# A change to a kernel

A Trainium2 kernel in raw Bass for eight cores. Each change is traced through the code before it is run; then its result is given, and at the end why.

## The inputs

From the reference program:

~~~python
kernel_name = 'mk_conv_preact_d2_conv_nhwc256_b5a441'
_drawn_inputs = setup_inputs
def setup_inputs(seed: int = 0):
    np.random.seed(seed)
    _w = jnp.asarray
    def _rec_inputs():
        import jax
        import jax.numpy as jnp
        _gk = jax.random.key(seed)
        x = -8.268e-05 + 0.9999 * jax.random.normal(jax.random.fold_in(_gk, 1), (16, 112, 112, 256), jnp.float32)
        return x
    x = _rec_inputs()
    def _L0_conv_setup():
        import jax, jax.numpy as jnp
        import numpy as np
        @jax.custom_vjp
        def ste_sign(x):
            return jnp.where(x >= 0, jnp.ones((), x.dtype), -jnp.ones((), x.dtype))
        def _ste_fwd(x):
            return (ste_sign(x), x)
        def _ste_bwd(x, g):
            return (g * (jnp.abs(x) <= 1).astype(g.dtype),)
        ste_sign.defvjp(_ste_fwd, _ste_bwd)
        key = jax.random.key(seed)
        k1, k2 = jax.random.split(key)
        x = jax.random.normal(k1, (16, 112, 112, 256), dtype=jnp.float32)
        kernel = jax.random.normal(k2, (3, 3, 256, 1), dtype=jnp.float32) * 0.1
        return {'x': x, 'kernel': kernel}
    _L0_conv_all = _L0_conv_setup()
    _L0_conv_in = {k: v for k, v in _L0_conv_all.items() if k in ('kernel', )}
    del _L0_conv_all
    def _L1_conv_setup():
        import jax, jax.numpy as jnp
        import numpy as np
        @jax.custom_vjp
        def ste_sign(x):
            return jnp.where(x >= 0, jnp.ones((), x.dtype), -jnp.ones((), x.dtype))
        def _ste_fwd(x):
            return (ste_sign(x), x)
        def _ste_bwd(x, g):
            return (g * (jnp.abs(x) <= 1).astype(g.dtype),)
        ste_sign.defvjp(_ste_fwd, _ste_bwd)
        key = jax.random.key(seed)
        k1, k2 = jax.random.split(key)
        x = jax.random.normal(k1, (16, 112, 112, 256), dtype=jnp.float32)
        kernel = jax.random.normal(k2, (3, 3, 256, 1), dtype=jnp.float32) * 0.1
        return {'x': x, 'kernel': kernel}
    _L1_conv_all = _L1_conv_setup()
    _L1_conv_in = {k: v for k, v in _L1_conv_all.items() if k in ('kernel', )}
    del _L1_conv_all
    return {
        "x": x,
        "L0_conv_kernel": _L0_conv_in["kernel"],
        "L1_conv_kernel": _L1_conv_in["kernel"],
    }
def setup_inputs(seed=0):
    import zlib
    import numpy as np
    out = dict(_drawn_inputs(seed))
    spreads = {}
    factors = {}
    for name, (base, spread) in spreads.items():
        noise = np.random.default_rng([zlib.crc32(name.encode()), seed]).standard_normal(out[name].shape)
        drawn = base * np.exp(spread * noise) if base else spread * noise
        out[name] = jnp.asarray(drawn.astype(out[name].dtype))
    for name, factor in factors.items():
        out[name] = (out[name] * factor).astype(out[name].dtype)
    return out
~~~

## The kernel

This version passes the check below.

~~~python
from contextlib import ExitStack
import numpy as np
import concourse.bass as bass
from concourse import mybir
from concourse.bass_utils import run_bass_kernel_spmd
ALU = mybir.AluOpType
ACT = mybir.ActivationFunctionType
AXES = mybir.AxisListType
F32 = mybir.dt.float32
BF16 = mybir.dt.bfloat16
FP8 = mybir.dt.float8e4
U32 = mybir.dt.uint32
BYTE = mybir.dt.uint8
NCORES = 8
N, H, W, C = 16, 112, 112, 256
GROUP = 8
CC = C // NCORES
GROUPS = CC // GROUP
ITEMS = GROUPS * N
LAYERS = 2
TAPS = 3
M = 128
PITCH = H + 1
BAND_ROW = TAPS * PITCH
LAYER_BANDS = GROUP * BAND_ROW
GROUP_BANDS = LAYERS * LAYER_BANDS
FIRST_BANDS = LAYER_BANDS + M - PITCH
REGION = GROUP_BANDS + M - PITCH + 1
ROW_W = M + REGION
BAND_RING = 2
COPIES = 28
PAIR = 2
PAIRS = ITEMS // PAIR
GROUP_PAIRS = N // PAIR
BUFFERS = 15
FETCHED = 8
SLOTS = 2
SLOT_PITCH = 256
MEAN1_AT = PAIR * W
MEANS0_AT = MEAN1_AT + PAIR
HALVES = 2
HALF = GROUP // HALVES
BANK_CHANNELS = 512 // SLOT_PITCH
MEANS_CHANNEL = GROUP - BANK_CHANNELS
PARTS = tuple(range(c, c + BANK_CHANNELS) for c in range(0, GROUP, BANK_CHANNELS))
PLACE_AHEAD, STORE_ROWS_AHEAD = 5, 4
FIRST_LOAD_BANDS_PAIR = 2
WARM_UP = (26, 6, 5)
LAST_WARM_UP = 4
WARM_W = 512
RING = 2
SUMS = 8
CONSTANTS = 11
FIRST_ONES = 5
DVE_SUMMED = (1, 3, 5)
EDGE_SUMS, NEXT_SUMS = 3, 4
FIRST_FILLS = 4
AVERAGERS = 2
GAPS = 3
DMA = 16
STEEP = 2.0 ** 120
def twice(half_word):
    return float(np.array([half_word << 16 | half_word], np.uint32).view(np.float32)[0])
def sign_conv_kernel(nc, x, k, out):
    band_rows = nc.dram_tensor("band_rows", [COPIES, GROUPS, ROW_W], BYTE, kind="Internal").ap()
    with ExitStack() as ctx:
        def sb(name, shape, dt):
            return ctx.enter_context(nc.sbuf_tensor(name, shape, dt))
        def sem(name):
            return ctx.enter_context(nc.semaphore(name))
        pairs = sb("pairs", [H, BUFFERS, GROUP, PAIR, W], F32)
        bands = sb("bands", [H + 1, BAND_RING, REGION], FP8)
        signs = [sb(f"signs{layer}", [H + 1, RING, GROUP, PAIR, W + 2], BF16) for layer in range(LAYERS)]
        unread = [sb(f"unread{layer}", [H, RING, GROUP, W], BF16) for layer in range(LAYERS)]
        pair_sums = sb("pair_sums", [H, SUMS, 2 * PAIR], F32)
        means = sb("means", [H, SLOTS, PAIR], F32)
        conv_sums = sb("conv_sums", [H, SUMS, PAIR], F32)
        compared = sb("compared", [H, GROUP, W], BF16)
        steep = sb("steep", [H, GROUP, W], BF16)
        averager = sb("averager", [H, H], F32)
        minus_averager = sb("minus_averager", [H, H], F32)
        idle = sb("idle", [H, WARM_W], BF16)
        probe = sb("probe", [H, 1], BF16)
        row_taps = sb("row_taps", [COPIES, GROUPS, GROUP, LAYERS, TAPS, TAPS], F32)
        rows = sb("rows", [COPIES, ROW_W], FP8)
        first_tap_sums = sb("first_tap_sums", [1, 3, GROUP, LAYERS, TAPS], F32)
        first_sums = sb("first_sums", [1, LAYERS, GROUP, TAPS, PITCH], FP8)
        last_half_sums = sb("last_half_sums", [H, PAIR], F32)
        taps = sb("taps", [LAYERS * CC, TAPS, TAPS], F32)
        tap_sums = sb("tap_sums", [LAYERS * CC, 3, TAPS], F32)
        sum_rows = sb("sum_rows", [LAYERS * CC, BAND_ROW + 1], FP8)
        slots = ctx.enter_context(nc.psum_tensor("slots", [M, SLOTS, GROUP, SLOT_PITCH], F32))
        idle_set = sem("idle_set")
        rows_cleared = sem("rows_cleared")
        constants_set = sem("constants_set")
        first_tap_sums_ready = sem("first_tap_sums_ready")
        first_sums_set = sem("first_sums_set")
        first_sums0_filled = sem("first_sums0_filled")
        row_taps_loaded = sem("row_taps_loaded")
        row_taps_signed = sem("row_taps_signed")
        taps_placed = sem("taps_placed")
        taps_loaded = sem("taps_loaded")
        taps_signed = sem("taps_signed")
        tap_sums_ready = sem("tap_sums_ready")
        sum_rows_ready = sem("sum_rows_ready")
        rows_stored = sem("rows_stored")
        layer1_loaded = sem("layer1_loaded")
        bands_loaded = [sem(f"bands_loaded{g}") for g in range(GROUPS)]
        loaded = [sem(f"loaded{b}") for b in range(BUFFERS)]
        stored = [sem(f"stored{b}") for b in range(BUFFERS)]
        image_sum_ready = sem("image_sum_ready")
        dve_sum_ready = sem("dve_sum_ready")
        conv_sum_ready = sem("conv_sum_ready")
        own_mean0_ready = sem("own_mean0_ready")
        last_half_total_ready = sem("last_half_total_ready")
        totals_ready = sem("totals_ready")
        means_ready = sem("means_ready")
        means_taken = sem("means_taken")
        compared_ready = sem("compared_ready")
        steep_ready = sem("steep_ready")
        first_sign0_ready = sem("first_sign0_ready")
        sign0_ready = sem("sign0_ready")
        conv0_ready = sem("conv0_ready")
        last_half_ready = sem("last_half_ready")
        sign1_ready = sem("sign1_ready")
        conv1_ready = sem("conv1_ready")
        added = sem("added")
        def pair(p):
            return pairs[:, p % BUFFERS, :, :, :]
        def item(i):
            return pairs[:, i // PAIR % BUFFERS, :, i % PAIR, :]
        def channels_of(half):
            return slice(half * HALF, (half + 1) * HALF)
        def slot_of(i):
            j = i % PAIR
            return slots[0:H, i // PAIR % SLOTS, :, j * W:(j + 1) * W]
        def means1_and_carried(p):
            return slots[0:H, p % SLOTS, MEANS_CHANNEL, MEAN1_AT:MEANS0_AT + PAIR]
        def means1(p):
            return slots[0:H, p % SLOTS, MEANS_CHANNEL, MEAN1_AT:MEANS0_AT]
        def carried(p):
            return slots[0:H, p % SLOTS, MEANS_CHANNEL, MEANS0_AT:MEANS0_AT + PAIR]
        def minus_mean1(i):
            at = MEAN1_AT + i % PAIR
            return slots[0:H, i // PAIR % SLOTS, MEANS_CHANNEL, at:at + 1]
        def own_mean0(i):
            return slots[0:H, i // PAIR, i % PAIR * BANK_CHANNELS, MEANS0_AT:MEANS0_AT + 1]
        def minus_mean0(i):
            at = i % PAIR
            return means[:, i // PAIR % SLOTS, at:at + 1]
        def image_sums(p):
            return pair_sums[:, (p - SLOTS) % SUMS, PAIR:2 * PAIR]
        def image_sum(i):
            return image_sums(i // PAIR)[:, i % PAIR:i % PAIR + 1]
        def sign_of(layer, i, channels):
            return signs[layer][0:H, i // PAIR % RING, channels, i % PAIR, 1:W + 1]
        def act_summed(i):
            return sum(1 for before in range(i + 1) if before not in DVE_SUMMED)
        def pieces(p):
            return {PAIRS - 1: GROUP // BANK_CHANNELS, PAIRS - 2: HALVES}.get(p, 1)
        def place_pair(g):
            return GROUP_PAIRS * (g - 1) - PLACE_AHEAD
        def store_rows_pair(g):
            return GROUP_PAIRS * (g - 1) - STORE_ROWS_AHEAD
        def load_bands_pair(g):
            return GROUP_PAIRS * (g - 1) if g >= BAND_RING else FIRST_LOAD_BANDS_PAIR
        def place_taps(g):
            row = rows[:, M:M + GROUP_BANDS].rearrange("r (l c d t) -> r l c d t", l=LAYERS, d=TAPS, t=PITCH)
            for dy in range(TAPS):
                nc.vector.tensor_scalar(row[:, :, :, :, TAPS - 1 - dy],
                                        row_taps[:, g, :, :, dy, :].rearrange("r c l d -> r l c d"),
                                        -4.0, None, ALU.mult, saturate=False).then_inc(taps_placed, 1)
        def store_rows(queue, g):
            queue.wait_ge(taps_placed, TAPS * (g + 1))
            queue.dma_start(band_rows[:, g, :], rows[:, :].bitcast(BYTE)).then_inc(rows_stored, DMA)
        def load_bands(queue, g, first, end, signal, partitions=range(0, H, COPIES)):
            for h in partitions:
                src = bass.AP(band_rows.tensor, g * ROW_W + M + 1 - h + first,
                              [[GROUPS * ROW_W - 1, COPIES], [1, end - first]])
                queue.dma_start(bands[h:h + COPIES, g % BAND_RING, first:end].bitcast(BYTE), src).then_inc(signal, DMA)
        def load_first_sums(queue, first, end, signal):
            flat = first_sums[:, :, :, :, :].rearrange("p l c d t -> p (l c d t)")
            queue.dma_start(bands[H:H + 1, 0, first:end].bitcast(BYTE), flat[:, first:end].bitcast(BYTE)).then_inc(signal, DMA)
        def load_sums(queue, g):
            for layer in range(LAYERS):
                channel = layer * CC + g * GROUP
                where = bands[H:H + 1, g % BAND_RING, layer * LAYER_BANDS:(layer + 1) * LAYER_BANDS]
                queue.dma_start(where.bitcast(BYTE).rearrange("p (c t) -> p c t", c=GROUP),
                                sum_rows[channel:channel + GROUP, 0:BAND_ROW].bitcast(BYTE)
                                ).then_inc(bands_loaded[g], DMA)
        block = ctx.enter_context(nc.Block())
        @block.sync
        def _(sp):
            def load(p):
                if p >= BUFFERS:
                    sp.wait_ge(stored[p % BUFFERS], p // BUFFERS * DMA)
                sp.dma_start(pair(p), x[p]).then_inc(loaded[p % BUFFERS], DMA)
            def store(p, channels):
                sp.dma_start(out[p, :, channels, :, :], pair(p)[:, channels, :, :]).then_inc(stored[p % BUFFERS], DMA)
            sp.dma_start(row_taps[:, :, :, :, :, :].rearrange("r g c l a b -> r (g c l a b)"),
                         bass.AP(k.tensor, 0, [[0, COPIES], [1, CC * LAYERS * TAPS * TAPS]])
                         ).then_inc(row_taps_loaded, DMA)
            load(0)
            sp.wait_ge(constants_set, GAPS)
            sp.wait_ge(rows_stored, DMA)
            load_bands(sp, 0, 0, FIRST_BANDS, bands_loaded[0], range(0, H // 2, COPIES))
            sp.wait_ge(first_sums_set, NEXT_SUMS)
            sp.wait_ge(first_sums0_filled, 1)
            load_first_sums(sp, 0, FIRST_BANDS, bands_loaded[0])
            load(1)
            load(2)
            load_bands(sp, 0, FIRST_BANDS, REGION - 1, layer1_loaded)
            sp.wait_ge(first_sums_set, NEXT_SUMS + 1)
            load_first_sums(sp, FIRST_BANDS, GROUP_BANDS, layer1_loaded)
            for p in range(3, FETCHED):
                load(p)
            store_rows(sp, 1)
            for p in range(PAIRS):
                if p + FETCHED < PAIRS:
                    load(p + FETCHED)
                for piece in range(pieces(p)):
                    size = GROUP // pieces(p)
                    sp.wait_ge(added, len(PARTS) * p + len(PARTS) // pieces(p) * (piece + 1))
                    store(p, slice(piece * size, (piece + 1) * size))
                for g in range(1, GROUPS):
                    if g >= BAND_RING and p == store_rows_pair(g):
                        store_rows(sp, g)
                    if p == load_bands_pair(g):
                        sp.wait_ge(rows_stored, DMA * (g + 1))
                        if g >= BAND_RING:
                            sp.wait_ge(conv1_ready, len(PARTS) * GROUP_PAIRS * (g - 1))
                        load_bands(sp, g, 0, REGION - 1, bands_loaded[g])
                        load_sums(sp, g)
            for b in range(BUFFERS):
                sp.wait_ge(stored[b], sum(pieces(p) for p in range(PAIRS) if p % BUFFERS == b) * DMA)
        @block.gpsimd
        def _(pool):
            mean = 1.0 / (H * W * GROUP)
            fills = [(averager[:, :], mean), (minus_averager[:, :], -mean),
                     (bands[96:H + 1, :, GROUP_BANDS:].bitcast(F32), 0.0),
                     (signs[0][96:H + 1, 1, :, :, :].bitcast(F32), twice(0xBF80))]
            fills += [(signs[0][96:H + 1, 0, :, :, :].bitcast(F32), twice(0xBF80))]
            fills += [(signs[1][96:H + 1, r, :, :, :].bitcast(F32), twice(0x3F80)) for r in range(RING)]
            fills += [(signs[layer][0:H, :, :, :, edge:edge + 1], beside)
                      for layer, beside in enumerate((-0.5, 0.5)) for edge in (0, W + 1)]
            for count, (where, value) in enumerate(fills):
                if count == FIRST_FILLS:
                    pool.wait_ge(taps_placed, TAPS)
                    pool.wait_ge(first_sums_set, EDGE_SUMS)
                if count:
                    pool.wait_ge(constants_set, count)
                nc.gpsimd.memset(where, value).then_inc(constants_set, 1)
            def clip0(i):
                nc.gpsimd.tensor_scalar(sign_of(0, i, slice(0, GROUP)), (compared if i % PAIR else steep)[:, :, :],
                                        0.0, -1.0, ALU.min, ALU.max).then_inc(sign0_ready, 1)
            def total(p):
                pool.wait_ge(conv_sum_ready, PAIR * (p + 1))
                if p >= SUMS:
                    pool.wait_ge(means_ready, p - SUMS + 1)
                where, first = pair_sums[:, p % SUMS, 0:PAIR], conv_sums[:, p % SUMS, :]
                if p == PAIRS - 1:
                    nc.gpsimd.tensor_tensor(where, image_sums(p), last_half_sums[:, :], ALU.add
                                            ).then_inc(last_half_total_ready, 1)
                    pool.wait_ge(last_half_total_ready, 1)
                    pool.wait_ge(conv_sum_ready, PAIR * (p + 1) + PAIR)
                    nc.gpsimd.tensor_tensor(where, where, first, ALU.add).then_inc(totals_ready, 1)
                else:
                    nc.gpsimd.tensor_tensor(where, image_sums(p), first, ALU.add).then_inc(totals_ready, 1)
            total(0)
            for p in range(PAIRS - 1):
                if p + SLOTS < PAIRS:
                    even, odd = (p + SLOTS) * PAIR, (p + SLOTS) * PAIR + 1
                    pool.wait_ge(means_taken, p + 1)
                    if p:
                        pool.wait_ge(sign0_ready, PAIR * p)
                    nc.gpsimd.tensor_scalar(steep[:, :, :], item(even), minus_mean0(even), STEEP,
                                            ALU.add, ALU.mult).then_inc(steep_ready, 1)
                    pool.wait_ge(conv0_ready, p + 1)
                    pool.wait_ge(steep_ready, p + 1)
                    clip0(even)
                    pool.wait_ge(compared_ready, p + 1)
                    clip0(odd)
                total(p + 1)
        @block.scalar
        def _(act):
            def sum_image(i):
                p = i // PAIR
                if i % PAIR == 0:
                    act.wait_ge(loaded[p % BUFFERS], (p // BUFFERS + 1) * DMA)
                if p >= SUMS:
                    act.wait_ge(totals_ready, p - SUMS + 1)
                count = act_summed(i) - 1
                if count >= RING:
                    act.wait_ge(image_sum_ready, count - RING + 1)
                nc.scalar.activation(unread[0][:, count % RING, :, :], item(i), ACT.Copy, scale=-1.0,
                                     accum_out=image_sum(i)).then_inc(image_sum_ready, 1)
            def sum_conv(i):
                p = i // PAIR
                act.wait_ge(conv0_ready, p + 1)
                if p >= SUMS:
                    act.wait_ge(totals_ready, p - SUMS + 1)
                if i >= RING:
                    act.wait_ge(conv_sum_ready, i - RING + 1)
                nc.scalar.activation(unread[1][:, i % RING, :, :], slot_of(i), ACT.Copy,
                                     accum_out=conv_sums[:, p % SUMS, i % PAIR:i % PAIR + 1]).then_inc(conv_sum_ready, 1)
            def sum_last_conv():
                p = PAIRS - 1
                act.wait_ge(totals_ready, p - SUMS + 1)
                for half in range(HALVES):
                    if half:
                        act.wait_ge(conv0_ready, p + 1)
                    else:
                        act.wait_ge(last_half_ready, 1)
                    channels = channels_of(half)
                    for j in range(PAIR):
                        sums = conv_sums[:, p % SUMS, j:j + 1] if half else last_half_sums[:, j:j + 1]
                        act.wait_ge(conv_sum_ready, (p + half) * PAIR + j - RING + 1)
                        nc.scalar.activation(unread[1][:, j, channels, :], slot_of(p * PAIR + j)[:, channels, :], ACT.Copy,
                                             accum_out=sums).then_inc(conv_sum_ready, 1)
            def compare(i):
                p = i // PAIR - SLOTS
                act.wait_ge(means_taken, p + 1)
                if p:
                    act.wait_ge(sign0_ready, PAIR * p)
                nc.scalar.activation(compared[:, :, :], item(i), ACT.Sign, bias=minus_mean0(i)).then_inc(compared_ready, 1)
            for layer in range(LAYERS):
                act.dma_start(taps[layer * CC:(layer + 1) * CC, :, :], k[:, layer, :, :]).then_inc(taps_loaded, DMA)
            act.wait_ge(idle_set, 1)
            nc.scalar.activation(probe[:, :], idle[:, 0:1], ACT.Sign)
            store_rows(act, 0)
            act.wait_ge(first_tap_sums_ready, 3)
            nc.scalar.activation(first_sums[:, 0, :, :, 1:H - 1],
                                 first_tap_sums[:, 2, :, 0, :].unsqueeze(3).broadcast_to([1, GROUP, TAPS, H - 2]),
                                 ACT.Copy, scale=2.0, saturate=False).then_inc(first_sums0_filled, 1)
            act.wait_ge(constants_set, GAPS)
            act.wait_ge(rows_stored, DMA)
            load_bands(act, 0, 0, FIRST_BANDS, bands_loaded[0], range(H // 2, H, COPIES))
            for i in range(SLOTS * PAIR):
                if i not in DVE_SUMMED:
                    sum_image(i)
            def sum_images(first, end):
                for i in range(first, min(end, ITEMS)):
                    if i not in DVE_SUMMED:
                        sum_image(i)
            summed = SLOTS * PAIR
            for p in range(PAIRS):
                if p == PAIRS - 1:
                    sum_last_conv()
                else:
                    for j in range(PAIR):
                        sum_conv(p * PAIR + j)
                sum_images(summed, summed + PAIR)
                summed += PAIR
                if p + SLOTS < PAIRS:
                    compare((p + SLOTS) * PAIR + 1)
                if p == 1:
                    sum_images(summed, summed + PAIR)
                    summed += PAIR
        @block.vector
        def _(dve):
            nc.vector.memset(idle[:, :].bitcast(U32), 0).then_inc(idle_set, 1)
            nc.vector.memset(rows[:, :].bitcast(U32), 0).then_inc(rows_cleared, 1)
            dve.wait_ge(row_taps_loaded, DMA)
            nc.vector.tensor_scalar(row_taps[:, 0, :, :, :, :], row_taps[:, 0, :, :, :, :], 0.0, 0.5, ALU.is_ge, ALU.subtract
                                    ).then_inc(row_taps_signed, 1)
            dve.wait_ge(rows_cleared, 1)
            dve.wait_ge(row_taps_signed, 1)
            place_taps(0)
            own_taps = row_taps[0:1, 0, :, :, :, :]
            upper, lower, whole = (first_tap_sums[:, s, :, :, :] for s in range(3))
            nc.vector.tensor_tensor(upper, own_taps[:, :, :, 0, :], own_taps[:, :, :, 1, :], ALU.add
                                    ).then_inc(first_tap_sums_ready, 1)
            nc.vector.tensor_tensor(lower, own_taps[:, :, :, 1, :], own_taps[:, :, :, 2, :], ALU.add
                                    ).then_inc(first_tap_sums_ready, 1)
            dve.wait_ge(first_tap_sums_ready, 2)
            nc.vector.tensor_tensor(whole, upper, own_taps[:, :, :, 2, :], ALU.add).then_inc(first_tap_sums_ready, 1)
            by_channel = first_sums[:, :, :, :, :].rearrange("p l c d t -> p c l d t")
            nc.vector.tensor_scalar(by_channel[:, :, :, :, 0], lower, 2.0, None, ALU.mult,
                                    saturate=False).then_inc(first_sums_set, 1)
            for column in (H - 1, H):
                nc.vector.tensor_scalar(by_channel[:, :, :, :, column], upper, 2.0, None, ALU.mult,
                                        saturate=False).then_inc(first_sums_set, 1)
            dve.wait_ge(first_tap_sums_ready, 3)
            for first, end in ((0, 1), (1, GROUP)):
                nc.vector.tensor_scalar(first_sums[:, 1, first:end, :, 1:H - 1],
                                        whole[:, first:end, 1, :].unsqueeze(3).broadcast_to([1, end - first, TAPS, H - 2]),
                                        2.0, None, ALU.mult, saturate=False).then_inc(first_sums_set, 1)
            def sum_image(i):
                dve.wait_ge(loaded[i // PAIR], DMA)
                nc.vector.tensor_reduce(image_sum(i), item(i), AXES.XY, ALU.add, negate=True).then_inc(dve_sum_ready, 1)
            def sign0(i):
                dve.wait_ge(own_mean0_ready, i + 1)
                nc.vector.tensor_scalar(sign_of(0, i, slice(0, GROUP)), item(i), own_mean0(i), 1.0,
                                        ALU.is_ge, ALU.subtract).then_inc(first_sign0_ready, 1)
            sum_image(1)
            dve.wait_ge(constants_set, FIRST_ONES)
            sign0(0)
            sign0(1)
            dve.wait_ge(taps_loaded, LAYERS * DMA)
            nc.vector.tensor_scalar(taps[:, :, :], taps[:, :, :], 0.0, 0.5,
                                    ALU.is_ge, ALU.subtract).then_inc(taps_signed, 1)
            dve.wait_ge(taps_signed, 1)
            upper, lower, whole = (tap_sums[:, s, :] for s in range(3))
            nc.vector.tensor_tensor(upper, taps[:, 0, :], taps[:, 1, :], ALU.add).then_inc(tap_sums_ready, 1)
            nc.vector.tensor_tensor(lower, taps[:, 1, :], taps[:, 2, :], ALU.add).then_inc(tap_sums_ready, 1)
            dve.wait_ge(tap_sums_ready, 2)
            nc.vector.tensor_tensor(whole, upper, taps[:, 2, :], ALU.add).then_inc(tap_sums_ready, 1)
            dve.wait_ge(tap_sums_ready, 3)
            sums = sum_rows[:, 0:BAND_ROW].rearrange("c (d t) -> c d t", d=TAPS)
            nc.vector.tensor_scalar(sums, whole.unsqueeze(2).broadcast_to([LAYERS * CC, TAPS, PITCH]),
                                    2.0, None, ALU.mult, saturate=False).then_inc(sum_rows_ready, 1)
            dve.wait_ge(sum_rows_ready, 1)
            nc.vector.tensor_scalar(sums[:, :, 0], lower, 2.0, None, ALU.mult,
                                    saturate=False).then_inc(sum_rows_ready, 1)
            nc.vector.tensor_scalar(sums[:, :, H - 1], upper, 2.0, None, ALU.mult,
                                    saturate=False).then_inc(sum_rows_ready, 1)
            nc.vector.tensor_scalar(row_taps[:, 1:, :, :, :, :], row_taps[:, 1:, :, :, :, :], 0.0, 0.5, ALU.is_ge, ALU.subtract
                                    ).then_inc(row_taps_signed, 1)
            dve.wait_ge(row_taps_signed, 2)
            dve.wait_ge(rows_stored, DMA)
            place_taps(1)
            sum_image(3)
            sign0(2)
            sign0(3)
            sum_image(5)
            def take_means(p):
                dve.wait_ge(means_ready, p + 1)
                if p + SLOTS < PAIRS:
                    nc.vector.tensor_copy(means[:, p % SLOTS, :], carried(p)).then_inc(means_taken, 1)
            def bit1(p, half):
                if p >= RING:
                    dve.wait_ge(conv1_ready, len(PARTS) * (p - RING + 1))
                channels = channels_of(half)
                for i in range(p * PAIR, (p + 1) * PAIR):
                    nc.vector.scalar_tensor_tensor(sign_of(1, i, channels), slot_of(i)[:, channels, :], minus_mean1(i),
                                                   item(i)[:, channels, :], ALU.subtract, ALU.is_le).then_inc(sign1_ready, 1)
            def add(p, part):
                dve.wait_ge(conv1_ready, len(PARTS) * p + part + 1)
                channels = slice(PARTS[part].start, PARTS[part].stop)
                where = pair(p)[:, channels, :, :]
                taken = slots[0:H, p % SLOTS, channels, 0:PAIR * W].rearrange("h c (j w) -> h c j w", j=PAIR)
                nc.vector.tensor_tensor(where, where, taken, ALU.subtract).then_inc(added, 1)
            for p in range(PAIRS):
                take_means(p)
                for half in range(HALVES):
                    bit1(p, half)
                kept = len(PARTS) // HALVES
                if p == PAIRS - 1:
                    for part in range(len(PARTS) - kept, len(PARTS)):
                        add(p - 1, part)
                for part in range(len(PARTS) - kept if p == PAIRS - 2 else len(PARTS)):
                    add(p, part)
                for g in range(BAND_RING, GROUPS):
                    if p == place_pair(g):
                        dve.wait_ge(rows_stored, DMA * g)
                        place_taps(g)
        @block.tensor
        def _(pe):
            def warm_up(count):
                for _ in range(count):
                    nc.tensor.matmul(slots[:, SLOTS - 1, GROUP - BANK_CHANNELS:GROUP, :].rearrange("m c w -> m (c w)"),
                                     idle[:, 0:M], idle[:, :], start=True, stop=True, skip_group_check=True)
            def keep_warm(slot, count):
                for _ in range(count):
                    nc.tensor.matmul(slots[:, slot, 0:BANK_CHANNELS, 0:PAIR * W], idle[:, 0:M],
                                     idle[:, 0:BANK_CHANNELS * PAIR * W].rearrange("h (c w) -> h c w", c=BANK_CHANNELS),
                                     start=False, stop=True, skip_group_check=True)
            def bring_own_mean0(i):
                if i in DVE_SUMMED:
                    pe.wait_ge(dve_sum_ready, DVE_SUMMED.index(i) + 1)
                else:
                    pe.wait_ge(image_sum_ready, act_summed(i))
                nc.tensor.matmul(own_mean0(i), minus_averager[:, :], image_sum(i),
                                 start=True, stop=True, skip_group_check=True).then_inc(own_mean0_ready, 1)
            def bring_means(p):
                pe.wait_ge(totals_ready, p + 1)
                if p + SLOTS < PAIRS:
                    pe.wait_ge(image_sum_ready, act_summed((p + SLOTS + 1) * PAIR - 1))
                    if p == 0:
                        pe.wait_ge(dve_sum_ready, len(DVE_SUMMED))
                    where, what = means1_and_carried(p), pair_sums[:, p % SUMS, :]
                else:
                    where, what = means1(p), pair_sums[:, p % SUMS, 0:PAIR]
                nc.tensor.matmul(where, averager[:, :], what,
                                 start=False, stop=True, skip_group_check=True).then_inc(means_ready, 1)
            def conv(layer, p, part):
                g = p // GROUP_PAIRS
                channels = PARTS[part]
                if layer == 1:
                    if channels.start % HALF == 0:
                        pe.wait_ge(sign1_ready, (HALVES * p + channels.start // HALF + 1) * PAIR)
                elif p < SLOTS:
                    if part == 0:
                        pe.wait_ge(first_sign0_ready, (p + 1) * PAIR)
                else:
                    if part == 0:
                        pe.wait_ge(sign0_ready, (p - SLOTS + 1) * PAIR)
                    pe.wait_ge(added, len(PARTS) * (p - SLOTS) + part + 1)
                if p == 0 and part == 0:
                    pe.wait_ge(constants_set, CONSTANTS)
                    if layer == 1:
                        pe.wait_ge(layer1_loaded, (H // COPIES + 1) * DMA)
                if layer == 0 and p % GROUP_PAIRS == 0 and part == 0:
                    pe.wait_ge(bands_loaded[g], (H // COPIES + (LAYERS if g else 1)) * DMA)
                for c in channels:
                    for dx in range(TAPS):
                        at = ((layer * GROUP + c) * TAPS + dx) * PITCH
                        last = nc.tensor.matmul(
                            slots[:, p % SLOTS, c, 0:PAIR * W], bands[:, g % BAND_RING, at:at + M],
                            signs[layer][:, p % RING, c, :, dx:dx + W],
                            start=(layer == 0 and c % BANK_CHANNELS == 0 and dx == 0),
                            stop=(layer == 1 and dx == TAPS - 1), skip_group_check=True)
                        if layer == 0 and c == BANK_CHANNELS - 1 and dx == TAPS - 1 and p >= SLOTS:
                            bring_means(p - SLOTS + 1)
                if layer == 1:
                    last.then_inc(conv1_ready, 1)
                elif channels.stop == GROUP:
                    last.then_inc(conv0_ready, 1)
                elif p == PAIRS - 1 and channels.stop == HALF:
                    last.then_inc(last_half_ready, 1)
            pe.wait_ge(idle_set, 1)
            warm_up(WARM_UP[0])
            pe.wait_ge(constants_set, AVERAGERS)
            bring_own_mean0(0)
            bring_own_mean0(1)
            warm_up(WARM_UP[1])
            for part in range(len(PARTS)):
                conv(0, 0, part)
            bring_own_mean0(2)
            bring_own_mean0(3)
            warm_up(WARM_UP[2])
            for part in range(len(PARTS)):
                conv(0, 1, part)
                if part == len(PARTS) // HALVES - 1:
                    bring_means(0)
            for p in range(PAIRS):
                for part in range(len(PARTS)):
                    conv(1, p, part)
                if p + SLOTS >= PAIRS and p + 1 < PAIRS:
                    bring_means(p + 1)
                if p == PAIRS - 2:
                    pe.wait_ge(added, len(PARTS) * p + 1)
                    keep_warm(p % SLOTS, LAST_WARM_UP)
                if p + SLOTS < PAIRS:
                    for part in range(len(PARTS)):
                        conv(0, p + SLOTS, part)
def build_program():
    nc = bass.Bass("TRN2", target_bir_lowering=False)
    x = nc.dram_tensor("x", [PAIRS, H, GROUP, PAIR, W], F32, kind="ExternalInput").ap()
    k = nc.dram_tensor("k", [CC, LAYERS, TAPS, TAPS], F32, kind="ExternalInput").ap()
    out = nc.dram_tensor("out", [PAIRS, H, GROUP, PAIR, W], F32, kind="ExternalOutput").ap()
    sign_conv_kernel(nc, x, k, out)
    return nc
def kernel(x, L0_conv_kernel, L1_conv_kernel):
    x = np.asarray(x).reshape(N // PAIR, PAIR, H, W, NCORES, GROUPS, GROUP).transpose(4, 5, 0, 2, 6, 1, 3)
    x = np.ascontiguousarray(x).reshape(NCORES, PAIRS, H, GROUP, PAIR, W)
    k = np.stack([np.asarray(a).reshape(TAPS, TAPS, C).transpose(2, 0, 1)
                  for a in (L0_conv_kernel, L1_conv_kernel)], axis=1)
    in_maps = [{"x": x[c], "k": np.ascontiguousarray(k[c * CC:(c + 1) * CC])} for c in range(NCORES)]
    res = run_bass_kernel_spmd(build_program(), in_maps, core_ids=list(range(NCORES)))
    out = np.stack([res.results[c]["out"] for c in range(NCORES)])
    out = out.reshape(NCORES, GROUPS, N // PAIR, H, GROUP, PAIR, W).transpose(2, 5, 3, 6, 0, 1, 4)
    return np.ascontiguousarray(out).reshape(N, H, W, C)
~~~

## The check

Each version is built for the chip and then run in the instruction-level simulator with its race detector on. The run must end, and the outputs must be finite and agree with the reference within bounds. A version can fail by a data race, a semaphore race, a deadlock, NaN or inf, wrong values, a read of memory that it has not written, or a refusal by the build. The simulator fills memory that was never written with NaN and refuses most reads of bytes that still belong to an earlier tile.

## Change 1, to the kernel above

~~~diff
--- before.py
+++ after.py
@@ -45,14 +45,16 @@
 PARTS = tuple(range(c, c + BANK_CHANNELS) for c in range(0, GROUP, BANK_CHANNELS))
 PLACE_AHEAD, STORE_ROWS_AHEAD = 5, 4
 FIRST_LOAD_BANDS_PAIR = 2
-WARM_UP = (26, 6, 5)
+WARM_UP = (22, 8, 6)
 LAST_WARM_UP = 4
 WARM_W = 512
 RING = 2
 SUMS = 8
 CONSTANTS = 11
 FIRST_ONES = 5
-DVE_SUMMED = (1, 3, 5)
+DVE_SUMMED = (0, 1, 3, 5)
+FIRST_ROWS_W = M + 1 + FIRST_BANDS
+ROWS_PAIR = 5
 EDGE_SUMS, NEXT_SUMS = 3, 4
 FIRST_FILLS = 4
 AVERAGERS = 2
@@ -103,6 +105,7 @@
         taps_signed = sem("taps_signed")
         tap_sums_ready = sem("tap_sums_ready")
         sum_rows_ready = sem("sum_rows_ready")
+        first_rows_stored = sem("first_rows_stored")
         rows_stored = sem("rows_stored")
         layer1_loaded = sem("layer1_loaded")
         bands_loaded = [sem(f"bands_loaded{g}") for g in range(GROUPS)]
@@ -170,6 +173,12 @@
                 nc.vector.tensor_scalar(row[:, :, :, :, TAPS - 1 - dy],
                                         row_taps[:, g, :, :, dy, :].rearrange("r c l d -> r l c d"),
                                         -4.0, None, ALU.mult, saturate=False).then_inc(taps_placed, 1)
+        def rows_done(g):
+            return (g + 1) * DMA
+        def store_first_rows(queue):
+            queue.wait_ge(taps_placed, TAPS)
+            for first, end, signal in ((0, FIRST_ROWS_W, first_rows_stored), (FIRST_ROWS_W, ROW_W, rows_stored)):
+                queue.dma_start(band_rows[:, 0, first:end], rows[:, first:end].bitcast(BYTE)).then_inc(signal, DMA)
         def store_rows(queue, g):
             queue.wait_ge(taps_placed, TAPS * (g + 1))
             queue.dma_start(band_rows[:, g, :], rows[:, :].bitcast(BYTE)).then_inc(rows_stored, DMA)
@@ -201,20 +210,10 @@
                          bass.AP(k.tensor, 0, [[0, COPIES], [1, CC * LAYERS * TAPS * TAPS]])
                          ).then_inc(row_taps_loaded, DMA)
             load(0)
-            sp.wait_ge(constants_set, GAPS)
-            sp.wait_ge(rows_stored, DMA)
-            load_bands(sp, 0, 0, FIRST_BANDS, bands_loaded[0], range(0, H // 2, COPIES))
-            sp.wait_ge(first_sums_set, NEXT_SUMS)
-            sp.wait_ge(first_sums0_filled, 1)
-            load_first_sums(sp, 0, FIRST_BANDS, bands_loaded[0])
-            load(1)
-            load(2)
-            load_bands(sp, 0, FIRST_BANDS, REGION - 1, layer1_loaded)
-            sp.wait_ge(first_sums_set, NEXT_SUMS + 1)
-            load_first_sums(sp, FIRST_BANDS, GROUP_BANDS, layer1_loaded)
-            for p in range(3, FETCHED):
+            for p in range(1, FETCHED):
                 load(p)
-            store_rows(sp, 1)
+                if p == ROWS_PAIR:
+                    store_rows(sp, 1)
             for p in range(PAIRS):
                 if p + FETCHED < PAIRS:
                     load(p + FETCHED)
@@ -226,7 +225,7 @@
                     if g >= BAND_RING and p == store_rows_pair(g):
                         store_rows(sp, g)
                     if p == load_bands_pair(g):
-                        sp.wait_ge(rows_stored, DMA * (g + 1))
+                        sp.wait_ge(rows_stored, rows_done(g))
                         if g >= BAND_RING:
                             sp.wait_ge(conv1_ready, len(PARTS) * GROUP_PAIRS * (g - 1))
                         load_bands(sp, g, 0, REGION - 1, bands_loaded[g])
@@ -327,14 +326,21 @@
                 act.dma_start(taps[layer * CC:(layer + 1) * CC, :, :], k[:, layer, :, :]).then_inc(taps_loaded, DMA)
             act.wait_ge(idle_set, 1)
             nc.scalar.activation(probe[:, :], idle[:, 0:1], ACT.Sign)
-            store_rows(act, 0)
+            store_first_rows(act)
             act.wait_ge(first_tap_sums_ready, 3)
             nc.scalar.activation(first_sums[:, 0, :, :, 1:H - 1],
                                  first_tap_sums[:, 2, :, 0, :].unsqueeze(3).broadcast_to([1, GROUP, TAPS, H - 2]),
                                  ACT.Copy, scale=2.0, saturate=False).then_inc(first_sums0_filled, 1)
             act.wait_ge(constants_set, GAPS)
-            act.wait_ge(rows_stored, DMA)
-            load_bands(act, 0, 0, FIRST_BANDS, bands_loaded[0], range(H // 2, H, COPIES))
+            act.wait_ge(first_sums_set, NEXT_SUMS)
+            act.wait_ge(first_sums0_filled, 1)
+            load_first_sums(act, 0, FIRST_BANDS, bands_loaded[0])
+            act.wait_ge(first_rows_stored, DMA)
+            load_bands(act, 0, 0, FIRST_BANDS, bands_loaded[0])
+            act.wait_ge(rows_stored, rows_done(0))
+            load_bands(act, 0, FIRST_BANDS, REGION - 1, layer1_loaded)
+            act.wait_ge(first_sums_set, NEXT_SUMS + 1)
+            load_first_sums(act, FIRST_BANDS, GROUP_BANDS, layer1_loaded)
             for i in range(SLOTS * PAIR):
                 if i not in DVE_SUMMED:
                     sum_image(i)
@@ -392,6 +398,7 @@
                 dve.wait_ge(own_mean0_ready, i + 1)
                 nc.vector.tensor_scalar(sign_of(0, i, slice(0, GROUP)), item(i), own_mean0(i), 1.0,
                                         ALU.is_ge, ALU.subtract).then_inc(first_sign0_ready, 1)
+            sum_image(0)
             sum_image(1)
             dve.wait_ge(constants_set, FIRST_ONES)
             sign0(0)
@@ -417,7 +424,8 @@
             nc.vector.tensor_scalar(row_taps[:, 1:, :, :, :, :], row_taps[:, 1:, :, :, :, :], 0.0, 0.5, ALU.is_ge, ALU.subtract
                                     ).then_inc(row_taps_signed, 1)
             dve.wait_ge(row_taps_signed, 2)
-            dve.wait_ge(rows_stored, DMA)
+            dve.wait_ge(first_rows_stored, DMA)
+            dve.wait_ge(rows_stored, rows_done(0))
             place_taps(1)
             sum_image(3)
             sign0(2)
@@ -452,7 +460,7 @@
                     add(p, part)
                 for g in range(BAND_RING, GROUPS):
                     if p == place_pair(g):
-                        dve.wait_ge(rows_stored, DMA * g)
+                        dve.wait_ge(rows_stored, rows_done(g - 1))
                         place_taps(g)
         @block.tensor
         def _(pe):
~~~

### Trace

1. Hunks in order.
 - Constants: `WARM_UP` becomes (22, 8, 6), item 0 joins `DVE_SUMMED`, and `FIRST_ROWS_W` = 128+1+2727 = 2856 and `ROWS_PAIR` = 5 appear.
 - A new semaphore `first_rows_stored` is added.
 - New helpers are `rows_done` and `store_first_rows`, which splits the group 0 row store at column 2856.
 - SP loses its group 0 band and sum loads and its wait on `constants_set`. It now loads pairs 1..7, with `store_rows(sp, 1)` after load 5.
 - The SP main loop writes its wait as `rows_done(g)`.
 - ACT stores group 0 in two DMAs and takes every group 0 load into `bands`.
 - DVE adds `sum_image(0)`, waits on both row semaphores before `place_taps(1)`, and uses `rows_done(g - 1)` later.

2. Geometry of the split. PITCH = 113, BAND_ROW = 339, LAYER_BANDS = 2712, GROUP_BANDS = 5424, FIRST_BANDS = 2727, REGION = 5440, ROW_W = 5568. `load_bands` reads, for copy r of block h, columns 129-h-r+first up to 129-h-r+end. With first=0 and end=2727, h=0 and r=0 reads [129, 2856), while h=84 and r=27 reads [18, 2745). Could a read enter the second store, which may still be in flight? The largest exclusive end is 2856, exactly `FIRST_ROWS_W`, so `first_rows_stored` >= 16 covers every byte read. The store DMA of columns 2856..5567 is disjoint from those reads.

3. Second load: first=2727, end=5439. The reads run from 2745 (h+r=111) to 5568 (h+r=0), so they straddle both stores. ACT has passed `act.wait_ge(first_rows_stored, DMA)` and then `act.wait_ge(rows_stored, rows_done(0))`, with `rows_done(0)` = 16. Both parts have landed, since each full increment of 16 belongs to one DMA on its own semaphore.

4. Can another increment satisfy that wait at 16? `rows_stored` is also raised by `store_rows(sp, 1)`. That DMA waits for `taps_placed` >= 6, and the fourth to sixth increments come from `place_taps(1)`, behind `dve.wait_ge(rows_stored, rows_done(0))`. The first 16 must therefore be complete before any engine of the next DMA increments. Afterwards g=1 waits for 32; at p=3 DVE waits `rows_done(1)` = 32, and the g=2 load waits 48. The totals match one increment per group.

5. Overwriting `rows`. `place_taps(1)` writes the tile both stores read. DVE waits `first_rows_stored` 16 and `rows_stored` 16 first, so both source reads are finished. The stores themselves wait `taps_placed` >= 3, and DVE placed those taps only after `rows_cleared`. Every byte of [0, 5568) is written before it is stored.

6. Row 112 of `bands`. `load_first_sums(act, 0, FIRST_BANDS, ...)` reads flat 0..2726: all of layer 0 and 15 columns of layer 1, channel 0, dx 0. The `first_sums_set` increments are lower column (1), two upper columns (2, 3), channel 0 middle (4) and channels 1..7 middle (5). The wait at 4 covers the channel 0 part, and `first_sums0_filled` covers ACT's own layer 0 fill, so ACT does not rely on its queue order. The second load waits for 5. No unwritten byte is read.

7. Gap columns. Pool's third fill writes `bands[96:113, :, 5424:]`, and the layer 1 load writes up to 5438 there. ACT holds `constants_set` >= 3 before any band load. Was SP's removed wait needed for group 1? SP loads `bands` ring 1 at p=2, after `added` >= 12. That follows `conv1_ready`, and PE passed `constants_set` >= 11 before its first convolution, so the order remains. Rightmost matmul read: at=47*113=5311, ending at 5439, within the loaded area.

8. Counts at PE. `bands_loaded[0]` gets one sum load and four block loads, 80; PE waits (4+1)*16 = 80. `layer1_loaded` likewise gets 4+1 DMAs, and the wait is 80. Each wait asks for the full total, so completion order among those DMAs does not matter.

9. Moving item 0's sum. DVE writes `image_sum(0)` = `pair_sums[:, 6, 2:3]` after `loaded[0]` >= 16. DVE increments go item 0→1, 1→2, 3→3, 5→4. `bring_own_mean0(0)` waits `index+1` = 1, item 1 waits 2, item 3 waits 3. `bring_means(0)` waits `len(DVE_SUMMED)` = 4. The reduce has `negate=True`, like ACT's scale -1, and yields one fp32 value per partition; an SBUF source and destination are legal on VectorE.

10. ACT's numbering: item 2 has count 0, item 4 count 1, item 6 count 2 and waits `image_sum_ready` >= 1, guarding ring slot 0 of `unread[0]`. `act_summed(2)` = 1 and `act_summed(5)` = 2 match. Did ACT lose a needed pair wait? Even items 2 and 4 still wait `loaded[1]` and `loaded[2]`; `compare(5)` follows item 4's wait. DVE's `sign0(0)` reads pair 0 after its own wait. Item 30 still waits `loaded[0]` >= 32.

11. Reuse of slot 6: Pool's `total(0)` reads `image_sums(0)` after `conv_sum_ready`, which leads through conv0 and PE's waits on `dve_sum_ready`. ACT item 16 rewrites it after `totals_ready` >= 1. The write-after-write across DVE and ACT is ordered through that chain.

12. Is there a start-up cycle? SP stops after load 5 for `taps_placed` 6. DVE needs `loaded[0]`, `constants_set` 5, `own_mean0_ready` 2, `taps_loaded` 32 and the two stores. Pool's fifth fill needs `taps_placed` 3 and `first_sums_set` 3, both issued before `sum_image(0)`. PE's own means need only `constants_set` 2 and the sums. ACT's stores need `taps_placed` 3, and its loads need early DVE work. None of these needs load 6 or 7 or the group 1 store. No cycle forms.

13. Warm-up counts. These matmuls write slot 1, channels 6..7, one bank. Own means sit at slots 0 and 1, channels 0 and 2, in other banks; the PSUM page's zero region is only the bank written. Conv(0,1) later starts that bank afresh with `start=True` on channel 6, and nobody reads the bank before. `idle` is memset before use.

14. Store of `band_rows` group 1 from SP may overlap ACT's group 0 reads in time. The group 0 reads stay in columns 18..5567 of group 0, so the bytes are disjoint.

15. Weighing: no fault was found. The riskiest new access is the first band load beside the in-flight second row store; it closes on `FIRST_ROWS_W = M + 1 + FIRST_BANDS`, which equals the exclusive end 2856. Item 0's mean now rounds in DVE's order, as items 1 and 3 already do, and leaves a small numeric risk near the threshold. The forecast is that the version passes.

Verdict before the run: it passes the check (chance of passing: 93 in 100).

### Result

The version passed the check. It also gave the right result on a Trainium2 chip.

## Why change 1 passed

A near version failed with a semaphore race:

~~~text
SemaphoreRace: Activation (I-582) waits for semaphore $113 rows_stored >= 16, which can be met by Activation (I-574) (incremented it to 16) and also by Activation (I-575) (incremented it to 32): on hardware the wait may pass after either.
~~~

From that version to this one:

~~~diff
--- before.py
+++ after.py
@@ -106,4 +106,5 @@
         tap_sums_ready = sem("tap_sums_ready")
         sum_rows_ready = sem("sum_rows_ready")
+        first_rows_stored = sem("first_rows_stored")
         rows_stored = sem("rows_stored")
         layer1_loaded = sem("layer1_loaded")
@@ -174,9 +175,9 @@
                                         -4.0, None, ALU.mult, saturate=False).then_inc(taps_placed, 1)
         def rows_done(g):
-            return (g + 2) * DMA
+            return (g + 1) * DMA
         def store_first_rows(queue):
             queue.wait_ge(taps_placed, TAPS)
-            for first, end in ((0, FIRST_ROWS_W), (FIRST_ROWS_W, ROW_W)):
-                queue.dma_start(band_rows[:, 0, first:end], rows[:, first:end].bitcast(BYTE)).then_inc(rows_stored, DMA)
+            for first, end, signal in ((0, FIRST_ROWS_W, first_rows_stored), (FIRST_ROWS_W, ROW_W, rows_stored)):
+                queue.dma_start(band_rows[:, 0, first:end], rows[:, first:end].bitcast(BYTE)).then_inc(signal, DMA)
         def store_rows(queue, g):
             queue.wait_ge(taps_placed, TAPS * (g + 1))
@@ -335,5 +336,5 @@
             act.wait_ge(first_sums0_filled, 1)
             load_first_sums(act, 0, FIRST_BANDS, bands_loaded[0])
-            act.wait_ge(rows_stored, DMA)
+            act.wait_ge(first_rows_stored, DMA)
             load_bands(act, 0, 0, FIRST_BANDS, bands_loaded[0])
             act.wait_ge(rows_stored, rows_done(0))
@@ -424,4 +425,5 @@
                                     ).then_inc(row_taps_signed, 1)
             dve.wait_ge(row_taps_signed, 2)
+            dve.wait_ge(first_rows_stored, DMA)
             dve.wait_ge(rows_stored, rows_done(0))
             place_taps(1)
~~~

The easiest place to break was the split store of group 0. `store_first_rows` issues two DMAs back to back on ACT, and `load_bands(act, 0, 0, FIRST_BANDS, ...)` then reads `band_rows` columns 18 to 2855. All of these come from the first store, since `FIRST_ROWS_W` is 2856.

What keeps it right is `((0, FIRST_ROWS_W, first_rows_stored), (FIRST_ROWS_W, ROW_W, rows_stored))` together with `act.wait_ge(first_rows_stored, DMA)`.

In the near version both stores raised `rows_stored` and ACT waited for 16. The message names I-574 and I-575 as increments that can both meet the wait of I-582. They are the two stores, since no other Activation instruction raises `rows_stored`. The rule is in the message and in the Trainium skill's DMA page: completion is not FIFO per issuing engine, and two DMAs in flight on one semaphore can fill each other's count. The band load could then read rows that had not landed; that harm on a chip was not run.

`rows_stored` now gets its first 16 from the tail store alone. The next increment, from `store_rows(sp, 1)`, needs `taps_placed` 6, and `place_taps(1)` stands behind DVE's waits on both semaphores. Hence `rows_done(g)` is `(g + 1) * DMA`.

The trace in hindsight. The forecast was right, and Steps 3 and 4 decided it: each part of the split has its own count, and the next store on `rows_stored` cannot begin until the first 16 have been observed.

Step 12 is false where it says "PE's own means need only `constants_set` 2 and the sums". PE first waits `idle_set` 1. Items 2 and 3 also stand behind `conv(0, 0, part)`, which waits `first_sign0_ready` 2, `constants_set` 11 and `bands_loaded[0]` 80. No cycle follows, because none of those needs `store_rows(sp, 1)` or load 6 or 7.

Step 7 is too wide where it says that the rightmost matmul read, ending at 5439, is within the loaded area. That holds for partitions 0 to 111. In partition 112 the sums are loaded only up to column 5424, and columns 5424 to 5438 hold the zeros of Pool's third fill, which PE's wait for `constants_set` 11 covers.

The result settles Step 15's doubt about the rounding of item 0's mean for the inputs that were run.

To carry over. When one DMA is split into two in flight and a wait wants only the first part, check that this part has its own semaphore, and that any later DMA on the other semaphore is held until its earlier count has been waited for.
